# A change to a kernel

A Trainium2 kernel in Tile for eight cores. Each change is traced through the code before it is run; then its result is given, and at the end why.

## The inputs

From the reference program:

~~~python
kernel_name = 'mk_macaron_d1_jaxref_r8_64c3c9'
_drawn_inputs = setup_float32
def setup_float32(seed: int=0):
    np.random.seed(seed)
    _w = jnp.asarray
    def _L0_attn_setup():
        import jax, jax.numpy as jnp
        import numpy as np
        import math
        DIM = 128
        HEADS = 16
        DIM_K = DIM // HEADS
        SEQ = 256
        def _rope_tables(seq_len, dim):
            pos = jnp.arange(seq_len, dtype=jnp.float32)[:, None]
            freqs = jnp.exp(jnp.arange(0, dim, 2, dtype=jnp.float32) * (-math.log(10000.0) / dim))
            ang = pos * freqs
            return (jnp.cos(ang), jnp.sin(ang))
        def _apply_rope(x, cos, sin):
            even = x[..., ::2]
            odd = x[..., 1::2]
            return jnp.concatenate([even * cos - odd * sin, even * sin + odd * cos], axis=-1)
        key = jax.random.key(0)
        ks = jax.random.split(key, 6)
        B, S, D = (2, SEQ, DIM)
        scale = 1.0 / math.sqrt(D)
        return {'x': jax.random.normal(ks[0], (B, S, D), dtype=jnp.float32), 'wq': jax.random.normal(ks[1], (D, D), dtype=jnp.float32) * scale, 'wk': jax.random.normal(ks[2], (D, D), dtype=jnp.float32) * scale, 'wv': jax.random.normal(ks[3], (D, D), dtype=jnp.float32) * scale, 'wo_w': jax.random.normal(ks[4], (D, D), dtype=jnp.float32) * scale, 'wo_b': jax.random.normal(ks[5], (D,), dtype=jnp.float32) * 0.01}
    _L0_attn_in = _L0_attn_setup()
    def _L0_ffn_setup():
        import jax, jax.numpy as jnp
        import numpy as np
        E = 16
        K = 4
        B, S, H, I = (4, 128, 128, 256)
        key = jax.random.key(0)
        k0, k1, k2, k3 = jax.random.split(key, 4)
        scale = 0.02
        return {'hidden_states': jax.random.normal(k0, (B, S, H), jnp.float32), 'router_w': jax.random.normal(k1, (H, E), jnp.float32) * scale, 'router_b': jnp.zeros((E,), jnp.float32), 'w1': jax.random.normal(k2, (E, H, I), jnp.float32) * scale, 'b1': jnp.zeros((E, I), jnp.float32), 'w2': jax.random.normal(k3, (E, I, H), jnp.float32) * scale, 'b2': jnp.zeros((E, H), jnp.float32)}
    _L0_ffn_in = _L0_ffn_setup()
    _d = {'L0_attn_x': _L0_attn_in['x'], 'L0_attn_wq': _L0_attn_in['wq'], 'L0_attn_wk': _L0_attn_in['wk'], 'L0_attn_wv': _L0_attn_in['wv'], 'L0_attn_wo_w': _L0_attn_in['wo_w'], 'L0_attn_wo_b': _L0_attn_in['wo_b'], 'L0_ffn_router_w': _L0_ffn_in['router_w'], 'L0_ffn_router_b': _L0_ffn_in['router_b'], 'L0_ffn_w1': _L0_ffn_in['w1'], 'L0_ffn_b1': _L0_ffn_in['b1'], 'L0_ffn_w2': _L0_ffn_in['w2'], 'L0_ffn_b2': _L0_ffn_in['b2']}
    _x0 = _d['L0_attn_x']
    _d['L0_attn_x'] = jax.random.normal(jax.random.fold_in(jax.random.key(0), 1), (1, 2048, 128), dtype=_x0.dtype)
    del _x0
    return _d
def setup_float32(seed=0):
    import zlib
    import numpy as np
    out = dict(_drawn_inputs(seed))
    spreads = {'L0_ffn_router_b': (0.0, 0.1), 'L0_ffn_b1': (0.0, 0.8), 'L0_ffn_b2': (0.0, 0.1)}
    factors = {'L0_attn_wo_b': 4.698, 'L0_ffn_w1': 2.998, 'L0_ffn_w2': 2.694}
    for name, (base, spread) in spreads.items():
        noise = np.random.default_rng([zlib.crc32(name.encode()), seed]).standard_normal(out[name].shape)
        drawn = base * np.exp(spread * noise) if base else spread * noise
        out[name] = jnp.asarray(drawn.astype(out[name].dtype))
    for name, factor in factors.items():
        out[name] = (out[name] * factor).astype(out[name].dtype)
    return out
def setup_inputs():
    return {k: jnp.asarray(v).astype(jnp.bfloat16) for k, v in setup_float32(0).items()}
~~~

## The kernel

This version passes the check below.

~~~python
import math
import numpy as np
import concourse.bass as bass
from concourse import mybir
BF = mybir.dt.bfloat16
F32 = mybir.dt.float32
U32 = mybir.dt.uint32
ALU = mybir.AluOpType
ACTF = mybir.ActivationFunctionType
AX = mybir.AxisListType
E, I, H = 16, 256, 128
NH, DK = 16, 8
KC = 128 + NH * 9
LIMIT = 70.0
GROUPS = [list(range(8))]
def input_shard_spec():
    return {"L0_attn_x": (None, ("core_a", "core_b", "hbm"), None)}
def _rope_table():
    pos = np.arange(2048, dtype=np.float32)[:, None]
    freqs = np.exp(np.arange(0, 128, 2, dtype=np.float32) * (-math.log(10000.0) / 128)).astype(np.float32)
    ang = (pos * freqs).astype(np.float32)
    cos, sin = np.cos(ang), np.sin(ang)
    out = np.zeros((8, 128, 2, 256), np.float32)
    for r in range(8):
        for t in range(2):
            rows = r * 256 + 2 * np.arange(128) + t
            for half in range(2):
                out[r, half * 64:(half + 1) * 64, 0, t * 128:(t + 1) * 128] = cos[rows].T
                out[r, half * 64:(half + 1) * 64, 1, t * 128:(t + 1) * 128] = sin[rows].T
    return out.reshape(8, 128, 512)
def _consts():
    ident = np.eye(128, dtype=np.float32)
    mask = np.zeros((128, 4), np.float32)
    mask[np.arange(128), (np.arange(128) // 8) % 4] = 1.0
    iota = np.tile(np.arange(16, dtype=np.uint32), (128, 4)).view(np.float32)
    return np.concatenate([ident, mask, iota], axis=1)
def kernel(tc, ins, outs):
    nc = tc.nc
    ET = mybir.EngineType
    x_in = ins["L0_attn_x"]
    rope_dram = nc.inline_tensor(_rope_table(), name="rope_tab")
    const_dram = nc.inline_tensor(_consts(), name="const_tab")
    from contextlib import ExitStack
    with ExitStack() as ctx:
        P = ctx.enter_context(tc.sbuf_pool(name="persist", bufs=1))
        W = ctx.enter_context(tc.sbuf_pool(name="work", bufs=2))
        HB = ctx.enter_context(tc.sbuf_pool(name="hid", bufs=8))
        SM = ctx.enter_context(tc.sbuf_pool(name="small", bufs=4))
        PB = ctx.enter_context(tc.sbuf_pool(name="probs", bufs=4))
        PSP = ctx.enter_context(tc.psum_pool(name="ps", bufs=1))
        count = [0]
        def bank(b, shape, nm, dt=F32):
            count[0] += 1
            return PSP.tile(shape, dt, name=f"{nm}_{count[0]}", offset=2048 * b)
        x_bf = P.tile([128, 2, H], BF, name="x_bf")
        cst = P.tile([128, 196], F32, name="cst")
        ident = cst[:, 0:128]
        maskj = cst[:, 128:132]
        iota4 = cst[:, 132:196].bitcast(U32).rearrange("p (j e) -> p j e", j=4)
        b1p = P.tile([128, I], BF, name="b1p")
        ind = [P.tile([128, 4, 128], BF, name=f"ind{u}") for u in range(4)]
        warm = P.tile([128, 512], BF, name="warm")
        econ = P.tile([128, 3], F32, name="econ")
        nhalf = P.tile([128, 1], F32, name="nhalf")
        w1 = [P.tile([128, 4, I], BF, name=f"w1_{j}") for j in range(4)]
        w2 = [P.tile([128, 4, I], BF, name=f"w2_{j}") for j in range(4)]
        rw = P.tile([128, E], BF, name="rw")
        rwf = P.tile([128, E], F32, name="rwf")
        identb = P.tile([128, 128], BF, name="identb")
        maskT = P.tile([128, 4, 128], BF, name="maskT")
        rb = P.tile([128, E], BF, name="rb")
        b2r = P.tile([16, H], BF, name="b2r")
        wraw = P.tile([128, 4, 128], BF, name="wraw")
        wob = P.tile([128, H], BF, name="wob")
        rope = P.tile([128, 2, 256], F32, name="rope")
        nc.vector.memset(warm[:], 0.0)
        nc.vector.memset(b1p[:], 0.0)
        nc.gpsimd.memset(nhalf[:], -0.5)
        nc.gpsimd.memset(econ[:], math.e)
        def load_w1(j, eng):
            eng.dma_start(out=w1[j][:], in_=ins["L0_ffn_w1"][4 * j:4 * j + 4, :, :].rearrange("e h i -> h e i"))
        def load_w2(j, eng):
            eng.dma_start(out=w2[j][:], in_=ins["L0_ffn_w2"][4 * j:4 * j + 4, :, :].rearrange("e (p c) h -> p e (c h)", c=2))
        def row(ap, n):
            return ap.rearrange("(o e) -> o e", o=1).broadcast_to([128, n])
        pid = nc.partition_id()
        nc.sync.dma_start(out=x_bf[:], in_=x_in[0, :, :].rearrange("(p t) h -> p t h", t=2))
        nc.scalar.dma_start(out=b1p[0:16, :], in_=ins["L0_ffn_b1"][:, :])
        nc.sync.dma_start(out=cst[:], in_=const_dram[:, :])
        for i, n in enumerate(("wq", "wk", "wv", "wo_w")):
            nc.gpsimd.dma_start(out=wraw[:, i, :], in_=ins["L0_attn_" + n][:, :])
        load_w1(0, nc.sync)
        nc.sync.dma_start(out=rw[:], in_=ins["L0_ffn_router_w"][:, :])
        nc.sync.dma_start(out=rb[:], in_=row(ins["L0_ffn_router_b"][:], E))
        nc.scalar.preload_act_table(ACTF.Gelu)
        load_w1(1, nc.sync)
        load_w1(2, nc.sync)
        load_w2(0, nc.sync)
        nc.sync.dma_start(out=b2r[:], in_=ins["L0_ffn_b2"][:, :])
        load_w1(3, nc.sync)
        load_w2(1, nc.sync)
        load_w2(2, nc.sync)
        load_w2(3, nc.sync)
        nc.vector.tensor_copy(out=identb[:], in_=ident)
        nc.sync.dma_start(out=rope[:].rearrange("p a b -> p (a b)"), in_=rope_dram[bass.ds(pid, 1), :, :].rearrange("o p f -> (o p) f"))
        nc.sync.dma_start(out=wob[:], in_=row(ins["L0_attn_wo_b"][:], H))
        def ind_copy(u):
            nc.scalar.copy(out=ind[u][:], in_=ident[:, 4 * u:4 * u + 4].unsqueeze(2).broadcast_to([128, 4, 128]))
        pool_pid = nc.gpsimd.partition_id()
        pool_slot = [(pool_pid + (i + 1)) % 8 for i in range(7)]
        def warm_up(n, b):
            wps = bank(b, [128, 512], "wps")
            for _ in range(n):
                nc.tensor.matmul(wps[:], lhsT=warm[:, 0:128], rhs=warm[:], start=True, stop=True)
        warm_up(6, 7)
        def ln_stats(src):
            st = SM.tile([128, 6], F32, tag="st", name="st")
            nc.vector.bn_stats(out=st[:], in_=src)
            mv = SM.tile([128, 2], F32, tag="mv", name="mv")
            nc.vector.bn_aggr(out=mv[:], in_=st[:])
            rs = SM.tile([128, 1], F32, tag="rs", name="rs")
            ve = SM.tile([128, 1], F32, tag="ve", name="ve")
            nc.vector.tensor_scalar_add(ve[:], mv[:, 1:2], 1e-5)
            nc.gpsimd.tensor_tensor(out=rs[:], in0=ve[:], in1=nhalf[:], op=ALU.pow)
            return mv, rs
        def ln_apply(src, dst, mv, rs):
            nc.vector.tensor_scalar(out=dst, in0=src, scalar1=mv[:, 0:1], scalar2=rs[:], op0=ALU.subtract, op1=ALU.mult)
        class Moe:
            def __init__(self, t, xs, nm, xT, ps, hps, pos, engs, share=()):
                self.share = share
                self.t, self.xs, self.nm = t, xs, f"{nm}{t}"
                self.ps, self.hps, self.pos = ps, hps, pos
                self.xTf_copy, self.c_copy = engs
                self.hT, self.hp, self.po, self.added, self.pooled = {}, {}, {}, 0, False
                self.xT = xT[:, t * 128:(t + 1) * 128]
                self.acc = [P.tile([128, H], F32, name=f"acc{self.nm}_{k}") for k in range(3)]
            def pre(self):
                mv, rs = ln_stats(self.xs)
                yield
                xn = W.tile([128, H], F32, tag="xn", name="xn")
                ln_apply(self.xs, xn[:], mv, rs)
                yield
                ch = bank(self.ps, [128, 512], "ch")
                pt, pl, pc, pb = ch[:, 0:128], ch[:, 128:144], ch[0:16, 144:272], ch[:, 272:400]
                nc.tensor.transpose(out=pt, in_=xn[:], identity=ident)
                nc.vector.tensor_copy(out=self.xT, in_=pt)
                xTf = W.tile([128, H], F32, tag="xTf", name="xTf")
                self.xTf_copy(out=xTf[:], in_=pt)
                yield
                nc.tensor.matmul(pl, lhsT=xTf[:], rhs=rwf[:], start=True, stop=True)
                lg = SM.tile([128, E], F32, tag="lg", name="lg")
                nc.vector.tensor_tensor(out=lg[:], in0=pl, in1=rb[:], op=ALU.add)
                yield from self.weights(lg[:])
                yield
                nc.tensor.transpose(out=pc, in_=self.cw[:], identity=ident)
                cT = SM.tile([16, 128], BF, tag="cT", name="cT")
                self.c_copy(out=cT[:], in_=pc)
                yield
                nc.tensor.matmul(pb, lhsT=cT[:], rhs=b2r[:], start=True, stop=True)
                pbS = W.tile([128, H], F32, tag="pbS", name="pbS")
                self.c_copy(out=pbS[:], in_=pb)
                self.pool_add(pbS)
                yield
            def weights(self, lg):
                v8 = SM.tile([128, 8], F32, tag="v8", name="v8")
                nc.vector.max(out=v8[:], in_=lg)
                z = SM.tile([128, 3], F32, tag="z", name="z")
                nc.vector.tensor_tensor(out=z[:], in0=v8[:, 1:4], in1=v8[:, 0:1].broadcast_to([128, 3]), op=ALU.subtract)
                ez = P.tile([128, 4], F32, name=f"ez{self.nm}")
                nc.gpsimd.memset(ez[:, 0:1], 1.0)
                nc.gpsimd.tensor_tensor(out=ez[:, 1:4], in0=econ[:], in1=z[:], op=ALU.pow)
                i8 = SM.tile([128, 8], U32, tag="i8", name="i8")
                nc.vector.max_index(out=i8[:], in_max=v8[:], in_values=lg)
                eq = SM.tile([128, 4, E], F32, tag="eq", name="eq")
                nc.vector.tensor_tensor(out=eq[:], in0=iota4, in1=i8[:, 0:4].unsqueeze(2).broadcast_to([128, 4, E]), op=ALU.is_equal)
                yield
                ssum = SM.tile([128, 1], F32, tag="ssum", name="ssum")
                nc.vector.tensor_reduce(out=ssum[:], in_=ez[:], axis=AX.X, op=ALU.add)
                eqw = SM.tile([128, 4, E], F32, tag="eqw", name="eqw")
                nc.vector.tensor_tensor(out=eqw[:], in0=eq[:], in1=ez[:].unsqueeze(2).broadcast_to([128, 4, E]), op=ALU.mult)
                ri = SM.tile([128, 1], F32, tag="ri", name="ri")
                nc.vector.reciprocal(out=ri[:], in_=ssum[:])
                em = SM.tile([128, E], F32, tag="em", name="em")
                nc.vector.tensor_reduce(out=em[:], in_=eqw[:].rearrange("p j e -> p e j"), axis=AX.X, op=ALU.add)
                self.cw = P.tile([128, E], F32, name=f"cw{self.nm}")
                nc.vector.tensor_scalar(out=self.cw[:], in0=em[:], scalar1=ri[:], scalar2=0.5, op0=ALU.mult, op1=ALU.mult)
            def bias(self, u):
                hp = bank(self.hps[u], [128, 2, 4, 128], "hp")
                for c in range(2):
                    nc.tensor.matmul(hp[:, c, :, :], lhsT=b1p[:].rearrange("e (p c) -> e c p", c=2)[:, c, :],
                                     rhs=ind[u][:], start=True, stop=True, skip_group_check=True)
                self.hp[u] = hp
            def l1(self, u):
                if u not in self.hp:
                    self.bias(u)
                hp = self.hp.pop(u)
                for c in range(2):
                    for ee in range(4):
                        wt = w1[u][:, ee, :].rearrange("h (p c) -> h c p", c=2)
                        nc.tensor.matmul(hp[:, c, ee, :], lhsT=wt[:, c, :], rhs=self.xT, start=False, stop=True,
                                         skip_group_check=True)
                hT = HB.tile([128, 2, 4, 128], BF, tag="hT", name="hT")
                nc.scalar.activation(out=hT[:].rearrange("p c e n -> p (c e n)"), in_=hp[:].rearrange("p c e n -> p (c e n)"), func=ACTF.Gelu)
                self.hT[u] = hT
            def l2(self, u):
                hT = self.hT.pop(u)
                po = bank(self.pos[u], [128, 4, H], "po")
                for ee in range(4):
                    for c in range(2):
                        nc.tensor.matmul(po[:, ee, :], lhsT=hT[:, c, ee, :], rhs=w2[u][:, ee, c * 128:(c + 1) * 128],
                                         start=(c == 0), stop=(c == 1))
                self.po[u] = {ee: po[:, ee, :] for ee in range(4)}
            def pool_add(self, what):
                acc = self.acc[2][:]
                nc.gpsimd.tensor_tensor(out=acc, in0=acc if self.pooled else self.xs, in1=what[:], op=ALU.add)
                self.pooled = True
            def by_pool(self, po, cw):
                tmp = W.tile([128, H], F32, tag="tmp", name="tmp")
                nc.scalar.activation(out=tmp[:], in_=po, func=ACTF.Copy, scale=cw)
                self.pool_add(tmp)
            def add(self, u, ees=range(4)):
                po = self.po[u]
                for ee in ees:
                    if ee not in po:
                        continue
                    p, e = po.pop(ee), 4 * u + ee
                    cw = self.cw[:, e:e + 1]
                    if (u, ee) in self.share:
                        self.by_pool(p, cw)
                        continue
                    acc = self.acc[self.added % 2]
                    if self.added < 2:
                        nc.vector.tensor_scalar(out=acc[:], in0=p, scalar1=cw, scalar2=None, op0=ALU.mult)
                    else:
                        nc.vector.scalar_tensor_tensor(out=acc[:], in0=p, scalar=cw, in1=acc[:],
                                                       op0=ALU.mult, op1=ALU.add)
                    self.added += 1
            def merge(self):
                acc = self.acc[self.added % 2]
                nc.vector.tensor_tensor(out=acc[:], in0=acc[:], in1=self.acc[2][:], op=ALU.add)
                self.added += 1
            def add_last(self, u, y, other, send):
                po, (a, b, c) = self.po.pop(u), self.acc
                for ee, acc in ((0, a), (1, b), (2, a), (None, b), (3, a)):
                    if ee == 2:
                        other.final_sum(y[0][:])
                        send(0)
                    if ee is None:
                        nc.vector.tensor_tensor(out=b[:], in0=b[:], in1=c[:], op=ALU.add)
                    else:
                        nc.vector.scalar_tensor_tensor(out=acc[:], in0=po[ee], scalar=self.cw[:, 4 * u + ee:4 * u + ee + 1], in1=acc[:],
                                                       op0=ALU.mult, op1=ALU.add)
                self.final(y[1][:])
            def final(self, dst):
                nc.vector.tensor_tensor(out=dst, in0=self.acc[0][:], in1=self.acc[1][:], op=ALU.add)
        w1c = P.tile([128, E, I], BF, name="w1c")
        rwc = P.tile([128, E], BF, name="rwc")
        rw2 = P.tile([128, E], F32, name="rw2")
        xn2 = [P.tile([128, H], F32, name=f"xn2_{t}") for t in range(2)]
        c_dram = nc.dram_tensor("c_scratch", [E, 128], BF, kind="Internal")
        def fold_biases():
            nc.vector.tensor_tensor(out=rw2[:], in0=rwf[:], in1=rwc[:], op=ALU.subtract)
            nc.vector.tensor_copy(out=rw2[0:1, :], in_=rb[0:1, :])
            yield
            for j in range(4):
                for k in range(2):
                    w = w1[j][:, 2 * k:2 * k + 2, :]
                    nc.vector.tensor_tensor(out=w, in0=w, in1=w1c[:, 4 * j + 2 * k:4 * j + 2 * k + 2, :], op=ALU.subtract)
                nc.sync.dma_start(out=w1[j][0:1, :, :], in_=ins["L0_ffn_b1"][4 * j:4 * j + 4, :].rearrange("(o e) i -> o e i", o=1))
                yield
        class Moe2(Moe):
            def pre(self):
                mv, rs = ln_stats(self.xs)
                yield
                xn = xn2[self.t]
                ln_apply(self.xs[:, 1:H], xn[:, 1:H], mv, rs)
                ch = bank(self.ps, [128, 400], "ch")
                pt, pl, pc, pb = ch[:, 0:128], ch[:, 128:144], ch[0:16, 144:272], ch[:, 272:400]
                nc.tensor.transpose(out=pt, in_=xn[:], identity=ident)
                nc.vector.tensor_copy(out=self.xT, in_=pt)
                xTf = W.tile([128, H], F32, tag="xTf", name="xTf")
                self.xTf_copy(out=xTf[:], in_=pt)
                yield
                nc.tensor.matmul(pl, lhsT=xTf[:], rhs=rw2[:], start=True, stop=True)
                yield from self.weights(pl)
                yield
                nc.tensor.transpose(out=pc, in_=self.cw[:], identity=ident)
                self.cT = P.tile([16, 128], BF, name=f"cT2_{self.t}")
                self.c_copy(out=self.cT[:], in_=pc)
                if self.t == 1:
                    yield
                    nc.tensor.matmul(pb, lhsT=self.cT[:], rhs=b2r[:], start=True, stop=True)
                    pbS = W.tile([128, H], F32, tag="pbS", name="pbS")
                    act(out=pbS[:], in_=pb)
                    self.pool_add(pbS)
                else:
                    nc.sync.dma_start(out=c_dram[:, :], in_=self.cT[:])
                    self.cB = P.tile([128, E, 128], BF, name="cB")
                    nc.sync.dma_start(out=self.cB[:], in_=c_dram[:, :].rearrange("(o e) n -> o e n", o=1).broadcast_to([128, E, 128]))
                    yield
            def l1(self, u):
                hp = bank(self.hps[u], [128, 2, 4, 128], "hp")
                for c in range(2):
                    for ee in range(4):
                        wt = w1[u][:, ee, :].rearrange("h (p c) -> h c p", c=2)
                        nc.tensor.matmul(hp[:, c, ee, :], lhsT=wt[:, c, :], rhs=self.xT, start=True, stop=True)
                hT = HB.tile([128, 2, 4, 128], BF, tag="hT", name="hT")
                nc.scalar.activation(out=hT[:].rearrange("p c e n -> p (c e n)"), in_=hp[:].rearrange("p c e n -> p (c e n)"), func=ACTF.Gelu)
                self.hT[u] = hT
            def scale(self, u, eng, parts=range(2)):
                for i in parts:
                    h = self.hT[u][:, i, :, :]
                    eng.tensor_tensor(out=h, in0=h, in1=self.cB[:, 4 * u:4 * u + 4, :], op=ALU.mult)
            def l2_sum(self, u, first=False, last=False, chunks=(0, 1)):
                if first:
                    self.sum = bank(self.pos[0], [128, H], "posum")
                    nc.tensor.matmul(self.sum[:], lhsT=self.cT[:], rhs=b2r[:], start=True, stop=False)
                hT = self.hT[u]
                for c in chunks:
                    for ee in range(4):
                        nc.tensor.matmul(self.sum[:], lhsT=hT[:, c, ee, :], rhs=w2[u][:, ee, c * 128:(c + 1) * 128],
                                         start=False, stop=(last and c == 1 and ee == 3))
            def final_sum(self, dst):
                nc.vector.tensor_tensor(out=dst, in0=self.sum[:], in1=self.xs, op=ALU.add)
            def l2(self, u, shared=False):
                ees = [ee for ee in range(4) if ((u, ee) in self.share) == shared]
                po = bank((self.shared_bank if shared else self.pos)[u], [128, len(ees), H], "po")
                for i, ee in enumerate(ees):
                    for c in range(2):
                        nc.tensor.matmul(po[:, i, :], lhsT=self.hT[u][:, c, ee, :], rhs=w2[u][:, ee, c * 128:(c + 1) * 128],
                                         start=(c == 0), stop=(c == 1))
                    self.po.setdefault(u, {})[ee] = po[:, i, :]
            def add_shared(self, u):
                for ee in range(4):
                    if (u, ee) in self.share:
                        self.by_pool(self.po[u].pop(ee), self.cw[:, 4 * u + ee:4 * u + ee + 1])
        def step(g, n=1):
            for _ in range(n):
                next(g, None)
        wT = P.tile([128, 6, 128], BF, name="wT")
        def prep_weights(b):
            pw = bank(b, [128, 4, 128], "pw", BF)
            for i in range(4):
                nc.tensor.transpose(out=pw[:, i, :], in_=wraw[:, i, :], identity=identb[:])
            yield
            for i in (1, 0):
                if i == 0:
                    nc.vector.tensor_copy(out=wT[:, 4:6, :], in_=pw[:, 2:4, :])
                    yield
                pt = pw[:, i, :].rearrange("p (e two) -> p two e", two=2)
                copy = (act, dve)[i]
                copy(out=wT[:, 2 * i, :].rearrange("p (two e) -> p two e", two=2), in_=pt)
                if i:
                    nc.vector.tensor_scalar(out=wT[:, 2 * i + 1, 0:64], in0=pt[:, 1, :], scalar1=-1.0, scalar2=None, op0=ALU.mult)
                else:
                    nc.scalar.mul(wT[:, 2 * i + 1, 0:64], pt[:, 1, :], -1.0)
                copy(out=wT[:, 2 * i + 1, 64:128], in_=pt[:, 0, :])
            yield
        x1 = [P.tile([128, H], F32, name=f"x1_{t}") for t in range(2)]
        kv_own = [P.tile([128, KC + 2 * t], BF, name=f"kv_own{t}") for t in range(2)]
        kv_rem = [P.tile([128, 8, KC + 2 * t], BF, name=f"kv_rem{t}") for t in range(2)]
        qmax = P.tile([NH, 1], F32, name="qmax")
        kv_ord = [[P.tile([128, KC], BF, name=f"kv_ord{t}_{i}") for i in range(7)] for t in range(2)]
        qm = [P.tile([128, 4, 128], BF, name=f"qm{t}") for t in range(2)]
        def heads(ap, d):
            return ap.rearrange("p (h d) -> p h d", h=NH)
        qTs = []
        hm = P.tile([128, NH], BF, name="hm")
        with nc.allow_low_precision("0 and 1"):
            nc.vector.tensor_reduce(out=hm[:], in_=heads(ident, 8), axis=AX.X, op=ALU.add)
        def norms(tiles, b, dst):
            sq = W.tile([128, 2, 128], BF, tag="sq", name="sq")
            for i in range(2):
                nc.vector.tensor_tensor(out=sq[:, i, :], in0=tiles[i][:, 0:128], in1=tiles[i][:, 0:128], op=ALU.mult)
            yield
            ps = bank(b, [NH, 256], "norms")
            nc.tensor.matmul(ps[:], lhsT=hm[:], rhs=sq[:].rearrange("p a b -> p (a b)"), start=True, stop=True)
            nc.vector.tensor_reduce(out=dst, in_=ps[:], axis=AX.X, op=ALU.max)
        def qkv(t, cc, qb):
            mv, rs = ln_stats(x1[t][:])
            yield
            xn = W.tile([128, H], BF, tag="xnb", name="xnb")
            ln_apply(x1[t][:], xn[:], mv, rs)
            pt = bank(qb[0], [128, 128], "qkvt", BF)[:]
            nc.tensor.transpose(out=pt, in_=xn[:], identity=identb[:])
            xT2 = W.tile([128, H], BF, tag="xT2", name="xT2")
            nc.vector.tensor_copy(out=xT2[:], in_=pt)
            yield
            pk = bank(qb[0], [128, 3, 128], "kps")
            for ab in range(2):
                nc.tensor.matmul(pk[:, ab, :], lhsT=wT[:, 2 + ab, :], rhs=xT2[:], start=True, stop=True)
            def q_mm():
                pq = bank(qb[1], [128, 2, 128], "qps")
                for ab in range(2):
                    nc.tensor.matmul(pq[:, ab, :], lhsT=wT[:, ab, :], rhs=xT2[:], start=True, stop=True)
                return pq
            if qb[1] != qb[0]:
                pq = q_mm()
            nc.tensor.matmul(pk[:, 2, :], lhsT=xT2[:], rhs=wT[:, 4, :], start=True, stop=True)
            t1 = W.tile([128, 2, 128], F32, tag="t1", name="t1")
            nc.vector.tensor_tensor(out=t1[:], in0=pk[:, 0:2, :], in1=rope[:, :, t * 128:(t + 1) * 128], op=ALU.mult)
            nc.vector.tensor_tensor(out=kv_own[t][:, 0:128], in0=t1[:, 0, :], in1=t1[:, 1, :], op=ALU.add)
            (act, dve)[t](out=heads(kv_own[t][:, 128:KC], 9)[:, :, 0:8], in_=heads(pk[:, 2, :], 8))
            if t == 1:
                yield from norms([kv_own[0], kv_own[1]], qb[0], kv_own[1][0:NH, KC:KC + 1])
            recv = cc.sems[t]
            inc = cc.remote_dma_broadcast_einops(kv_rem[t][:], kv_own[t][:], remote_sem=recv, repeat="R p f -> S p R f")
            cc.wait_inc(recv, inc, acquire=[kv_rem[t][:]])
            if qb[1] == qb[0]:
                yield
                pq = q_mm()
            t2 = W.tile([128, 2, 128], F32, tag="t2", name="t2")
            nc.vector.tensor_tensor(out=t2[:], in0=pq[:], in1=rope[:, :, t * 128:(t + 1) * 128], op=ALU.mult)
            qT = W.tile([128, 128], BF, tag="qT", name="qT")
            nc.vector.tensor_tensor(out=qT[:], in0=t2[:, 0, :], in1=t2[:, 1, :], op=ALU.add)
            nc.vector.tensor_tensor(out=qm[t][:], in0=qT[:].unsqueeze(1).broadcast_to([128, 4, 128]), in1=maskT[:], op=ALU.mult)
            qTs.append(qT)
            if t == 1:
                yield from norms(qTs, qb[0], qmax[:])
            yield
        def reorder(t):
            for i in range(7):
                nc.gpsimd.tensor_copy(out=kv_ord[t][i][:], in_=kv_rem[t][:, bass.ds(pool_slot[i], 1), 0:KC].rearrange("p o f -> p (o f)"))
        scale = 1.0 / math.sqrt(DK)
        att = [P.tile([128, H], BF, name=f"att{t}") for t in range(2)]
        x2 = [P.tile([128, H], F32, name=f"x2_{t}") for t in range(2)]
        xw = [P.tile([128, H], F32, name=f"xw_{t}") for t in range(2)]
        class Attn:
            groups, lag = [], []
            sizes = [2, 2] + 40 * [3] + [2, 2]
            turn = 0
            def __init__(self, qt):
                self.qt = qt
                self.pv = bank(3 + qt, [128, NH, 9], "pv")
                self.n = 0
            def feed(self, src):
                for g in range(4):
                    Attn.groups.append((self, src, g, self.n == 0, self.n == 63))
                    self.n += 1
                while Attn.turn < len(Attn.sizes) and len(Attn.groups) >= Attn.sizes[Attn.turn]:
                    Attn.score_tile()
            @staticmethod
            def score_tile():
                n = Attn.sizes[Attn.turn]
                now, Attn.groups = Attn.groups[:n], Attn.groups[n:]
                sc = bank((0, 5)[Attn.turn % 2], [128, n, 4, 128], "sc")
                Attn.turn += 1
                for i, (at, src, g, _, _) in enumerate(now):
                    rows = slice(32 * g, 32 * g + 32)
                    nc.tensor.matmul(sc[:, i, :, :], lhsT=src[rows, 0:128], rhs=qm[at.qt][rows, :, :], start=True, stop=True)
                pr = PB.tile([128, 12, 128], BF, tag="pr", name="pr")
                nc.scalar.activation(out=pr[:, 0:4 * n, :], in_=sc[:].rearrange("p a b c -> p (a b) c"), func=ACTF.Exp, scale=scale)
                def pv():
                    for i, (at, src, g, first, last) in enumerate(now):
                        for hh in range(4):
                            nc.tensor.matmul(at.pv[:, 4 * g + hh, :], lhsT=pr[:, 4 * i + hh, :], rhs=heads(src[:, 128:KC], 9)[:, 4 * g + hh, :],
                                             start=(first and hh == 0), stop=(last and hh == 3), skip_group_check=True)
                Attn.lag.append(pv)
                if len(Attn.lag) > 2:
                    Attn.lag.pop(0)()
            @staticmethod
            def drain():
                while Attn.lag:
                    Attn.lag.pop(0)()
        FB = ctx.enter_context(tc.sbuf_pool(name="fallback", bufs=1))
        def safe_heads():
            kmax = FB.tile([NH, 1], F32, name="kmax")
            nc.vector.tensor_reduce(out=kmax[:], in_=kv_rem[1][0:NH, :, KC:KC + 1], axis=AX.XY, op=ALU.max)
            ok = FB.tile([NH, 1], F32, name="ok")
            nc.vector.tensor_scalar(out=ok[:], in0=kmax[:], scalar1=qmax[:], scalar2=(LIMIT / scale) ** 2, op0=ALU.mult, op1=ALU.is_lt)
            ones = FB.tile([NH, 128], F32, name="ones")
            nc.vector.memset(ones[:], 1.0)
            ps = bank(4, [128, 1], "safe")
            yield
            nc.tensor.matmul(ps[:], lhsT=ones[:], rhs=ok[:], start=True, stop=True)
            safe = FB.tile([128, 1], mybir.dt.int32, name="safe")
            nc.vector.tensor_copy(out=safe[:], in_=ps[:])
            nc.vector.tensor_scalar(out=unsafe[:], in0=ps[:], scalar1=NH - 0.5, scalar2=None, op0=ALU.is_lt)
            yield
            yield nc.values_load(safe[0:1, 0:1], engines=(ET.DVE, ET.Pool, ET.SP), min_val=0, max_val=NH, skip_runtime_bounds_check_because="a count of heads")
        unsafe = FB.tile([128, 1], U32, name="unsafe")
        att_max = [FB.tile([128, H], BF, name=f"att_max{t}") for t in range(2)]
        q_dram = nc.dram_tensor("q_scratch", [2, 128, 128], BF, kind="Internal")
        k_dram = nc.dram_tensor("k_scratch", [128, 16, 128], BF, kind="Internal")
        w_dram = nc.dram_tensor("w_scratch", [128, 128], BF, kind="Internal")
        wo1 = P.tile([128, 128], BF, name="wo1")
        v_dram = nc.dram_tensor("v_scratch", [128, 16, 128], BF, kind="Internal")
        def fallback(srcs):
            dma = nc.sync.dma_start
            qn = []
            with nc.allow_non_contiguous_dma("a transpose through DRAM"):
                for t in range(2):
                    dma(out=q_dram[t, :, :], in_=qTs[t][:])
                    qb = FB.tile([128, 128], BF, name=f"fqb{t}")
                    dma(out=qb[:], in_=q_dram[t, :, :].rearrange("d q -> q d"))
                    qn.append(FB.tile([128, 128], F32, name=f"fq{t}"))
                    nc.vector.tensor_copy(out=qn[t][:], in_=qb[:])
                for i, src in enumerate(srcs):
                    dma(out=k_dram[:, i, :], in_=src[:, 0:128])
                    vc = FB.tile([128, 128], BF, tag="fvc", name="fvc")
                    nc.vector.tensor_copy(out=heads(vc[:], 8), in_=heads(src[:, 128:KC], 9)[:, :, 0:8])
                    dma(out=v_dram[:, i, :].rearrange("d k -> k d"), in_=vc[:])
            for h in range(NH):
                def row_bc(dram, d, out):
                    dma(out=out, in_=dram[8 * h + d:8 * h + d + 1, :, :].rearrange("o i k -> o (i k)").broadcast_to([128, 2048]))
                k_bc = FB.tile([128, 8, 2048], BF, tag="fbck", name="fbck")
                for d in range(8):
                    row_bc(k_dram, d, k_bc[:, d, :])
                for t in range(2):
                    sc = FB.tile([128, 2048], F32, tag="fsc", name="fsc")
                    for d in range(8):
                        q = qn[t][:, 8 * h + d:8 * h + d + 1]
                        if d == 0:
                            nc.vector.tensor_scalar(out=sc[:], in0=k_bc[:, d, :], scalar1=q, scalar2=None, op0=ALU.mult)
                        else:
                            nc.vector.scalar_tensor_tensor(out=sc[:], in0=k_bc[:, d, :], scalar=q, in1=sc[:], op0=ALU.mult, op1=ALU.add)
                    mx = FB.tile([128, 1], F32, tag="fmx", name="fmx")
                    nc.vector.tensor_reduce(out=mx[:], in_=sc[:], axis=AX.X, op=ALU.max)
                    nc.vector.tensor_scalar(out=sc[:], in0=sc[:], scalar1=mx[:], scalar2=scale, op0=ALU.subtract, op1=ALU.mult)
                    pr = sc
                    nc.gpsimd.tensor_tensor(out=pr[:], in0=econ[:, 0:1].broadcast_to([128, 2048]), in1=sc[:], op=ALU.pow)
                    o = FB.tile([128, 10], F32, tag="fo", name="fo")
                    nc.vector.tensor_reduce(out=o[:, 8:9], in_=pr[:], axis=AX.X, op=ALU.add)
                    for d in range(8):
                        v_bc = FB.tile([128, 2048], BF, tag="fbcv", name="fbcv")
                        row_bc(v_dram, d, v_bc[:])
                        w = FB.tile([128, 2048], F32, tag="fw", name="fw")
                        nc.vector.tensor_tensor(out=w[:], in0=pr[:], in1=v_bc[:], op=ALU.mult)
                        nc.vector.tensor_reduce(out=o[:, d:d + 1], in_=w[:], axis=AX.X, op=ALU.add)
                    nc.vector.reciprocal(out=o[:, 9:10], in_=o[:, 8:9])
                    nc.vector.tensor_scalar(out=att_max[t][:, 8 * h:8 * h + 8], in0=o[:, 0:8], scalar1=o[:, 9:10], scalar2=None, op0=ALU.mult)
            dma(out=w_dram[:, :], in_=wT[:, 5, :])
            bc = FB.tile([128, 128, 128], BF, tag="fbck", name="fbcw")
            dma(out=bc[:].rearrange("p a b -> p (a b)"), in_=w_dram[:, :].rearrange("(o d) e -> o (d e)", o=1).broadcast_to([128, 128 * 128]))
            am = FB.tile([128, H], F32, name="fam")
            nc.vector.tensor_copy(out=am[:], in_=att_max[1][:])
            for d in range(128):
                nc.vector.scalar_tensor_tensor(out=xw[1][:], in0=bc[:, d, :], scalar=am[:, d:d + 1], in1=xw[1][:], op0=ALU.mult, op1=ALU.add)
            nc.vector.memset(wo1[:], 0.0)
            nc.vector.memset(qm[1][:], 0.0)
        def post(qt, at):
            pv = at.pv
            rc = SM.tile([128, NH], F32, tag="rc", name="rc")
            nc.vector.reciprocal(out=rc[:], in_=pv[:, :, 8])
            nc.vector.tensor_tensor(out=heads(att[qt][:], 8), in0=pv[:, :, 0:8], in1=rc[:].unsqueeze(2).broadcast_to([128, NH, DK]), op=ALU.mult)
            if qt == 0:
                nc.vector.copy_predicated(out=att[0][:], mask=unsafe[:].broadcast_to([128, H]), data=att_max[0][:])
            yield
            ps = bank(3 + qt, [128, 512], "wops")
            pt, po = ps[:, 0:64].bitcast(BF), ps[:, 64:192]
            nc.tensor.transpose(out=pt, in_=att[qt][:], identity=identb[:])
            aT = W.tile([128, H], BF, tag="aT", name="aT")
            nc.vector.tensor_copy(out=aT[:], in_=pt)
            yield
            nc.tensor.matmul(po, lhsT=aT[:], rhs=(wT[:, 5, :], wo1[:])[qt], start=True, stop=True)
            nc.vector.tensor_tensor(out=x2[qt][:], in0=po, in1=xw[qt][:], op=ALU.add)
            yield
        ctx.enter_context(tc.manual_schedule(engines={ET.PE, ET.Activation, ET.Pool, ET.SP}))
        act, dve, pcopy = nc.scalar.copy, nc.vector.tensor_copy, nc.gpsimd.tensor_copy
        xT = P.tile([128, 256], BF, name="xT_a")
        mA = Moe(0, x_bf[:, 0, :], "a", xT, 6, (0, 2, 4, 0), (2, 7, 2, 6), (act, act), share=((0, 3), (1, 3), (2, 3)))
        mB = Moe(1, x_bf[:, 1, :], "a", xT, 3, (4, 0, 4, 0), (7, 2, 4, 3), (act, dve))
        gA, gB, pw = mA.pre(), mB.pre(), prep_weights(7)
        with tc.manual_schedule(engines={ET.DVE}):
            ind_copy(0)
            step(gA)
            step(gB)
            ind_copy(1)
            nc.scalar.copy(out=rwf[:], in_=rw[:])
            for u in (2, 3):
                pcopy(out=ind[u][:], in_=ident[:, 4 * u:4 * u + 4].unsqueeze(2).broadcast_to([128, 4, 128]))
            mA.bias(0)
            step(gA)
            step(gB)
            step(gA)
            step(pw)
            mA.l1(0)
            mA.bias(1)
            step(gA)
            mA.l1(1)
            step(pw)
            mA.l1(2)
            step(gA)
            pcopy(out=maskT[:], in_=maskj.unsqueeze(2).broadcast_to([128, 4, 128]))
            for t in range(2):
                nc.gpsimd.memset(kv_own[t][:, 128:], 1.0)
            for t in range(2):
                nc.gpsimd.memset(att_max[t][:], 0.0)
            for t in range(2):
                nc.gpsimd.memset(xn2[t][:, 0:1], 1.0)
            step(pw)
            mA.bias(3)
            mA.l2(0)
            mA.l1(3)
            step(gA)
            mA.add(0)
            mA.l2(1)
            step(gB)
            step(gA)
            mA.add(1)
            mA.l2(2)
            mA.add(2)
            mA.l2(3)
            mB.l1(0)
            mA.add(3)
            mA.merge()
            mA.final(x1[0][:])
            with tc.collective(replica_groups=GROUPS, shared_outs=[kv_rem[0][:], kv_rem[1][:]], sems=2) as cc:
                qA, qB = qkv(0, cc, (6, 5)), qkv(1, cc, (4, 4))
                mB.l1(1)
                step(qA)
                step(gB)
                mB.l1(2)
                step(qA)
                mB.l2(0)
                step(gB)
                step(qA)
                mB.l1(3)
                mB.l2(1)
                mB.l2(2)
                a0 = Attn(0)
                a0.feed(kv_own[0])
                step(gB)
                step(gB)
                mB.l2(3)
                for u in (0, 1, 3, 2):
                    mB.add(u)
                mB.merge()
                reorder(0)
                mB.final(x1[1][:])
                for i in range(7):
                    a0.feed(kv_ord[0][i])
                    step(qB)
                reorder(1)
        nc.gpsimd.tensor_copy(out=wo1[:], in_=wT[:, 5, :])
        nc.gpsimd.memset(w1c[:, 0, 0:1], 0.0)
        nc.sync.dma_start(out=w1c[:], in_=ins["L0_ffn_w1"][:, 0, :].rearrange("(o e) i -> o e i", o=1).broadcast_to([128, E, I]))
        nc.sync.dma_start(out=rwc[:], in_=ins["L0_ffn_router_w"][0:1, :].broadcast_to([128, E]))
        for t in range(2):
            nc.gpsimd.tensor_tensor(out=xw[t][:], in0=x1[t][:], in1=wob[:], op=ALU.add)
        srcs = [kv_own[0], kv_own[1]] + [kv_ord[t][i] for t in range(2) for i in range(7)]
        a0.feed(kv_own[1])
        for i in range(7):
            a0.feed(kv_ord[1][i])
            if i == 1:
                checks = safe_heads()
                step(checks)
            if i == 2:
                step(checks)
            if i == 3:
                safe = next(checks)
            if i == 4:
                with tc.If(safe < NH):
                    fallback(srcs)
        a1 = Attn(1)
        fold = fold_biases()
        xT = P.tile([128, 256], BF, name="xT_b")
        mA = Moe2(0, x2[0][:], "b", xT, 3, (2, 0, 5, 2), (7,), (dve, dve))
        mB = Moe2(1, x2[1][:], "b", xT, 4, (0, 2, 5, 0), (3, 2, 5, 0), (dve, act), share=((1, 2), (1, 3), (2, 3)))
        mB.shared_bank = (None, 6, 3)
        def rest(m, t, at):
            yield from post(t, at)
            for n, _ in enumerate(m.pre()):
                yield
        rA, rB = rest(mA, 0, a0), rest(mB, 1, a1)
        for i, src in enumerate(srcs):
            a1.feed(src)
            if i >= 1:
                step(rA)
            if i in (3, 5, 7, 9, 11):
                step(fold)
        for _ in rA:
            pass
        mA.l1(0)
        Attn.drain()
        y = [P.tile([128, H], BF, name=f"y{t}") for t in range(2)]
        yall = P.tile([128, 8, 2, H], BF, name="yall")
        ctx.enter_context(tc.manual_schedule(engines={ET.DVE}))
        with tc.collective(replica_groups=GROUPS, shared_outs=[yall[:]], sems=2) as cc:
            def send(t):
                inc = cc.remote_dma_broadcast_einops(yall[:, :, t, :], y[t][:], remote_sem=cc.sems[t], repeat="R p f -> S p R f")
                cc.wait_inc(cc.sems[t], inc, acquire=[yall[:, :, t, :]])
            pool, vec = nc.gpsimd, nc.vector
            step(rB)
            mA.l1(1)
            step(rB)
            warm_up(1, 7)
            step(rB)
            mA.l1(2)
            mA.scale(0, pool, (0,))
            step(rB)
            mA.scale(0, vec, (1,))
            mA.scale(1, vec, (0,))
            mA.l1(3)
            mA.l2_sum(0, first=True, chunks=(0,))
            step(rB)
            mA.l2_sum(0, chunks=(1,))
            mA.scale(2, pool, (0,))
            mA.scale(1, vec, (1,))
            mA.scale(2, vec, (1,))
            mB.l1(0)
            step(rB)
            mA.scale(3, vec)
            mB.l1(1)
            mB.l1(2)
            mA.l2_sum(1)
            mB.l1(3)
            step(rB)
            mB.l2(0)
            mB.add(0)
            mB.l2(1)
            step(rB)
            mB.l2(1, shared=True)
            mB.add_shared(1)
            mB.l2(2)
            mA.l2_sum(2)
            mB.l2(3)
            mB.l2(2, shared=True)
            mB.add_shared(2)
            step(rB)
            mB.add(1)
            mB.add(2)
            mA.l2_sum(3, last=True)
            mB.add_last(3, y, mA, send)
            send(1)
        nc.sync.dma_start(out=outs[0][0, :, :].rearrange("(r p t) h -> p r (t h)", r=8, t=2), in_=yall[:].rearrange("p r t h -> p r (t h)"))
~~~

## The check

Each version is built for the chip and then run in the instruction-level simulator with its race detector on. The run must end, and the outputs must be finite and agree with the reference within bounds. A version can fail by a data race, a semaphore race, a deadlock, NaN or inf, wrong values, a read of memory that it has not written, or a refusal by the build. The simulator fills memory that was never written with NaN and refuses most reads of bytes that still belong to an earlier tile. Tile gives a tile its slot at its first write; tiles of one tag take their slots in the order in which the code first writes them, while other ready work may be reordered; a deadlock over slots is found when the kernel is built.

## Change 1, to the kernel above

~~~diff
--- before.py
+++ after.py
@@ -106,8 +106,6 @@
         nc.sync.dma_start(out=wob[:], in_=row(ins["L0_attn_wo_b"][:], H))
         def ind_copy(u):
             nc.scalar.copy(out=ind[u][:], in_=ident[:, 4 * u:4 * u + 4].unsqueeze(2).broadcast_to([128, 4, 128]))
-        pool_pid = nc.gpsimd.partition_id()
-        pool_slot = [(pool_pid + (i + 1)) % 8 for i in range(7)]
         def warm_up(n, b):
             wps = bank(b, [128, 512], "wps")
             for _ in range(n):
@@ -126,7 +124,9 @@
         def ln_apply(src, dst, mv, rs):
             nc.vector.tensor_scalar(out=dst, in0=src, scalar1=mv[:, 0:1], scalar2=rs[:], op0=ALU.subtract, op1=ALU.mult)
         class Moe:
-            def __init__(self, t, xs, nm, xT, ps, hps, pos, engs, share=()):
+            def __init__(self, t, xs, nm, xT, ps, hps, pos, engs, share=(), host=None):
+                self.host = host
+                self.fine = host is not None
                 self.share = share
                 self.t, self.xs, self.nm = t, xs, f"{nm}{t}"
                 self.ps, self.hps, self.pos = ps, hps, pos
@@ -140,13 +140,19 @@
                 xn = W.tile([128, H], F32, tag="xn", name="xn")
                 ln_apply(self.xs, xn[:], mv, rs)
                 yield
-                ch = bank(self.ps, [128, 512], "ch")
-                pt, pl, pc, pb = ch[:, 0:128], ch[:, 128:144], ch[0:16, 144:272], ch[:, 272:400]
+                if self.host is None:
+                    ch = self.ch = bank(self.ps, [128, 512], "ch")
+                    pt = ch[:, 0:128]
+                else:
+                    pt = self.host.ch[:, 272:400]
                 nc.tensor.transpose(out=pt, in_=xn[:], identity=ident)
                 nc.vector.tensor_copy(out=self.xT, in_=pt)
                 xTf = W.tile([128, H], F32, tag="xTf", name="xTf")
                 self.xTf_copy(out=xTf[:], in_=pt)
                 yield
+                if self.host is not None:
+                    ch = bank(self.ps, [128, 512], "ch")
+                pl, pc, pb = ch[:, 128:144], ch[0:16, 144:272], ch[:, 272:400]
                 nc.tensor.matmul(pl, lhsT=xTf[:], rhs=rwf[:], start=True, stop=True)
                 lg = SM.tile([128, E], F32, tag="lg", name="lg")
                 nc.vector.tensor_tensor(out=lg[:], in0=pl, in1=rb[:], op=ALU.add)
@@ -159,6 +165,7 @@
                 nc.tensor.matmul(pb, lhsT=cT[:], rhs=b2r[:], start=True, stop=True)
                 pbS = W.tile([128, H], F32, tag="pbS", name="pbS")
                 self.c_copy(out=pbS[:], in_=pb)
+                yield
                 self.pool_add(pbS)
                 yield
             def weights(self, lg):
@@ -176,12 +183,18 @@
                 yield
                 ssum = SM.tile([128, 1], F32, tag="ssum", name="ssum")
                 nc.vector.tensor_reduce(out=ssum[:], in_=ez[:], axis=AX.X, op=ALU.add)
+                if self.fine:
+                    yield
                 eqw = SM.tile([128, 4, E], F32, tag="eqw", name="eqw")
                 nc.vector.tensor_tensor(out=eqw[:], in0=eq[:], in1=ez[:].unsqueeze(2).broadcast_to([128, 4, E]), op=ALU.mult)
+                if self.fine:
+                    yield
                 ri = SM.tile([128, 1], F32, tag="ri", name="ri")
                 nc.vector.reciprocal(out=ri[:], in_=ssum[:])
                 em = SM.tile([128, E], F32, tag="em", name="em")
                 nc.vector.tensor_reduce(out=em[:], in_=eqw[:].rearrange("p j e -> p e j"), axis=AX.X, op=ALU.add)
+                if self.fine:
+                    yield
                 self.cw = P.tile([128, E], F32, name=f"cw{self.nm}")
                 nc.vector.tensor_scalar(out=self.cw[:], in0=em[:], scalar1=ri[:], scalar2=0.5, op0=ALU.mult, op1=ALU.mult)
             def bias(self, u):
@@ -399,6 +412,8 @@
             nc.tensor.matmul(pk[:, 2, :], lhsT=xT2[:], rhs=wT[:, 4, :], start=True, stop=True)
             t1 = W.tile([128, 2, 128], F32, tag="t1", name="t1")
             nc.vector.tensor_tensor(out=t1[:], in0=pk[:, 0:2, :], in1=rope[:, :, t * 128:(t + 1) * 128], op=ALU.mult)
+            if t == 0:
+                yield
             nc.vector.tensor_tensor(out=kv_own[t][:, 0:128], in0=t1[:, 0, :], in1=t1[:, 1, :], op=ALU.add)
             (act, dve)[t](out=heads(kv_own[t][:, 128:KC], 9)[:, :, 0:8], in_=heads(pk[:, 2, :], 8))
             if t == 1:
@@ -411,8 +426,12 @@
                 pq = q_mm()
             t2 = W.tile([128, 2, 128], F32, tag="t2", name="t2")
             nc.vector.tensor_tensor(out=t2[:], in0=pq[:], in1=rope[:, :, t * 128:(t + 1) * 128], op=ALU.mult)
+            if t == 0:
+                yield
             qT = W.tile([128, 128], BF, tag="qT", name="qT")
             nc.vector.tensor_tensor(out=qT[:], in0=t2[:, 0, :], in1=t2[:, 1, :], op=ALU.add)
+            if t == 0:
+                yield
             nc.vector.tensor_tensor(out=qm[t][:], in0=qT[:].unsqueeze(1).broadcast_to([128, 4, 128]), in1=maskT[:], op=ALU.mult)
             qTs.append(qT)
             if t == 1:
@@ -558,8 +577,8 @@
         ctx.enter_context(tc.manual_schedule(engines={ET.PE, ET.Activation, ET.Pool, ET.SP}))
         act, dve, pcopy = nc.scalar.copy, nc.vector.tensor_copy, nc.gpsimd.tensor_copy
         xT = P.tile([128, 256], BF, name="xT_a")
-        mA = Moe(0, x_bf[:, 0, :], "a", xT, 6, (0, 2, 4, 0), (2, 7, 2, 6), (act, act), share=((0, 3), (1, 3), (2, 3)))
-        mB = Moe(1, x_bf[:, 1, :], "a", xT, 3, (4, 0, 4, 0), (7, 2, 4, 3), (act, dve))
+        mA = Moe(0, x_bf[:, 0, :], "a", xT, 6, (0, 2, 4, 0), (2, 7, 3, 4), (act, act), share=[(1, ee) for ee in range(4)])
+        mB = Moe(1, x_bf[:, 1, :], "a", xT, 7, (0, 2, 0, 2), (4, 2, 3, 7), (act, dve), host=mA)
         gA, gB, pw = mA.pre(), mB.pre(), prep_weights(7)
         with tc.manual_schedule(engines={ET.DVE}):
             ind_copy(0)
@@ -573,60 +592,70 @@
             step(gA)
             step(gB)
             step(gA)
-            step(pw)
             mA.l1(0)
             mA.bias(1)
             step(gA)
             mA.l1(1)
             step(pw)
+            step(pw)
+            step(gB)
             mA.l1(2)
+            step(pw)
             step(gA)
             pcopy(out=maskT[:], in_=maskj.unsqueeze(2).broadcast_to([128, 4, 128]))
             for t in range(2):
                 nc.gpsimd.memset(kv_own[t][:, 128:], 1.0)
-            for t in range(2):
-                nc.gpsimd.memset(att_max[t][:], 0.0)
-            for t in range(2):
-                nc.gpsimd.memset(xn2[t][:, 0:1], 1.0)
-            step(pw)
+            pool_pid = nc.gpsimd.partition_id()
+            pool_slot = [(pool_pid + (i + 1)) % 8 for i in range(7)]
             mA.bias(3)
             mA.l2(0)
             mA.l1(3)
             step(gA)
             mA.add(0)
-            mA.l2(1)
-            step(gB)
-            step(gA)
-            mA.add(1)
             mA.l2(2)
             mA.add(2)
+            mA.l2(1)
+            mA.add(1)
+            step(gA)
+            step(gA)
             mA.l2(3)
-            mB.l1(0)
             mA.add(3)
             mA.merge()
             mA.final(x1[0][:])
+            mB.l1(0)
             with tc.collective(replica_groups=GROUPS, shared_outs=[kv_rem[0][:], kv_rem[1][:]], sems=2) as cc:
-                qA, qB = qkv(0, cc, (6, 5)), qkv(1, cc, (4, 4))
+                qA, qB = qkv(0, cc, (4, 5)), qkv(1, cc, (4, 4))
                 mB.l1(1)
                 step(qA)
                 step(gB)
                 mB.l1(2)
                 step(qA)
-                mB.l2(0)
+                step(qA)
+                step(gB)
+                step(qA)
+                step(gB)
+                step(qA)
                 step(gB)
                 step(qA)
                 mB.l1(3)
-                mB.l2(1)
-                mB.l2(2)
                 a0 = Attn(0)
                 a0.feed(kv_own[0])
                 step(gB)
+                mB.l2(0)
                 step(gB)
+                step(gB)
+                mB.l2(1)
+                mB.l2(2)
                 mB.l2(3)
-                for u in (0, 1, 3, 2):
+                reorder(0)
+                step(gB)
+                for t in range(2):
+                    nc.gpsimd.memset(att_max[t][:], 0.0)
+                for t in range(2):
+                    nc.gpsimd.memset(xn2[t][:, 0:1], 1.0)
+                for u in range(4):
                     mB.add(u)
                 mB.merge()
-                reorder(0)
                 mB.final(x1[1][:])
                 for i in range(7):
                     a0.feed(kv_ord[0][i])
~~~

### Trace

1. The diff, in order.
- `pool_pid`/`pool_slot` move from the preamble to after the `kv_own` memsets (Pool registers).
- `Moe.__init__` gains `host` and `fine`.
- `pre`: with a host, the transpose goes into `self.host.ch[:, 272:400]`, and its own `ch` opens one step later.
- A yield is added before `pool_add(pbS)`.
- `weights` gets three yields under `fine`.
- `qkv` gets three yields for t == 0.
- mA: `pos` (2,7,3,4), share all of u=1. mB: `ps` 7, `hps` (0,2,0,2), `pos` (4,2,3,7), host mA.
- The schedule is reordered; `qA` uses banks (4,5); the `att_max` and `xn2` memsets move after `reorder(0)`.

2. New names. `self.ch` is set in mA's third `pre` step. mB's third step comes after `mA.l1(1)` and two `step(pw)`, so `host.ch` exists. With no host, local `ch` is bound by the chained assignment; with a host, by the later `bank(self.ps, ...)`. The line with `pl, pc, pb` therefore always finds `ch`. `pool_slot` is read only inside `reorder`, first called within the collective, after it is bound. `Moe2` passes no host, so `fine` is False and its step counts stay the same.

3. Generator counts, since a missed step would leave `cw` or `acc[2]` unwritten. gA yields: stats, apply, xTf, mid-weights, after weights, cT, pbS, pool_add = 8. `step(gA)` occurs once, twice around the second `step(gB)`, after `bias(1)`, after `l1(2)`, after `l1(3)`, and twice after `add(1)`: 8. gB has 8 + 3 fine = 11. Steps: 2 early, 1 before `mA.l1(2)`, 1 after the first qA, 3 interleaved, 1 after `a0.feed(kv_own[0])`, 2 around `mB.l2(0)`, 1 after `reorder(0)`: 11. qA: stats, xT2, t1, t2, qT, qm = 6, stepped 6 times. pw: 3 working steps, all before `mA.l1(2)` ends its neighbourhood (third right after it). All counts close.

4. Producers before readers. `mA.add(0)` follows gA step 5, which writes `cw`. `mB.add` follows gB step 8 (`cw`) and step 11 (acc[2] = xs + pbS), so `mB.merge()` reads a written acc[2]. For mA, `add(1)` puts four products through `by_pool`: the first uses `self.xs`, the rest acc; then pbS. `added` counts u=0, 2, 3 = 12, so merge uses acc[0], and final sums acc[0] and acc[1]. Each of the 16 experts is counted once. `a0.feed(kv_own[0])` comes after qA step 6 wrote `qm[0]`, and `kv_own[0]` was written in step 4. `wT` is finished by pw step 3, before qA step 3.

5. Does B's transpose damage A's chunk? Columns 272:400 are A's `pb`, written only in gA step 7. Column reads by B (`self.xT` on DVE, `xTf` on ACT) are traced before it. All accesses are to one tile, so the tracked WAR makes A's `pb` matmul wait for those reads, and B's transpose wait for `lg` reading `pl` in that bank. Bits: per the Trainium skill's PSUM page, a start matmul clears the bank's bits, not its data; `pl` is a complete single-matmul group and nothing in `ch` accumulates across matmuls, so nothing is lost.

6. Banks, mA. hp tiles take 4096 B, two banks: u0 0-1, u1 2-3, u2 4-5, u3 0-1. `bias(3)` needs gelu 0, earlier on ACT. po0 bank 2 and po2 bank 3 need gelu 1, issued long before. po1 bank 7 needs pw's readers: DVE copies in pw steps 1 to 2 and ACT copies in step 3, all traced before. po3 bank 4 needs gelu 2. Bank 6 holds `ch`. No tile's first write precedes an earlier owner's last access in code order.

7. Banks, mB and qA. hp0 0-1 after gelu A3; hp1 2-3 after po A0 and po A2, read by `mA.add(0)` and `add(2)`. B's `ch` bank 7 after po A1, read by the four ACT copies. hp2 0-1 after gelu B0. qA `pt` bank 4 after po A3, read by `mA.add(3)`; pk bank 4 after the xT2 copy; pq bank 5 after hp A2. hp3 2-3 after gelu B1. Closed.

8. Attention overlap. sc turn 0 (n=2) takes 0-1, after gelu B2; turn 1 takes 5-6, after pq (t2, issued) and A's `ch` (last reader the pbS copy, issued). Then po B0 bank 4 after pk, read by t1 and the ACT copy into kv_own. po B1 bank 2 and po B2 bank 3 after gelu B3. po B3 bank 7 after B's `ch`, whose pbS copy was gB step 10. Question: does `a0.pv`, created on bank 3 before po B2, collide? Lag holds two entries after the first feed; the first `pv()` runs on the third score tile, in `a0.feed(kv_ord[0][0])`, after `mB.add(2)` was traced. A slot is taken at the first write, so po B2 comes first and is already read. Turn 2 takes 0-2, after `mB.add(1)`; turn 3 takes 5-7, after `mB.add(3)`; qB's `pt` takes bank 4, after `mB.add(0)`. In the middle, i=2 gives turns 4 and 5 on 0-2 and 5-7, as steady state.

9. In-order cycles. ACT: xTf A, gelu 0, gelu 1, xTf B, gelu 2, pw copies, gelu 3, cT, four tmp copies, pbS, gelu B0... The tag `tmp` has 2 slots, so the third copy waits for the first Pool add. Pool before it has ez work, maskT, memsets and the partition id, none waiting on later ACT work. PE's `pb` A waits for cT and B's DVE copy, both ahead of it. B's `pl` waits for the tmp copies, which need no later PE work.

10. Across cores: `pool_add(pbS)` of B now follows `reorder(0)` on Pool, so `mB.merge()` waits for all peers' first broadcast. That broadcast is traced in qA step 4 and depends on x1[0], and on no receive of `kv_rem`. The second broadcast depends on x1[1], hence on the first receive, never the reverse. DVE's `mB.add` calls precede merge, so PE's turn 2 gets its banks. No cycle. The internals of `wait_inc` are not printed; its order relative to the transfers is kept.

11. Moved Pool work. `att_max` and `xn2[:, 0:1]` are memset before `fallback`, `copy_predicated` and `Moe2.pre`. No new buffers are added; `xn`, `xTf`, `pbS`, `t1`, `qT` keep two uses within two slots, in order. Operands are legal: Pool touches SBUF only, and `by_pool` reads PSUM through ACT.

12. Weighing: the riskiest access is B's transpose in mA's `ch[:, 272:400]`, closed by A's `pb` being in the same tile and traced later, in gA step 7. The po B2/pv share of bank 3 closes through the lag. No fault was found; the forecast is a pass, with the remaining doubt in the unseen collective code and in the register read moved under the manual Pool order.

Verdict before the run: it passes the check (chance of passing: 88 in 100).

### Result

The version passed the check.

## Why change 1 passed

A near version deadlocked:

~~~text
concourse.bass_interp.DeadlockException: Deadlock detected!
Tile sc_22_546 (needed by I-547, InstMatmult from kernel.py::469) is waiting for a slot of tag 'offset=10240 bytes=4096 bufs=1 align_bytes=32' of pool 'ps' (bufs=1); live tiles on the bytes of that tag's free slots: ch_14_467.
If tiles on the same bytes must be live at the same time, give one of them other bytes, for example with offset= or a larger ring window.
Core 0, ins I-548, InstMatmult from kernel.py::469 deadlocked waiting for instruction I-547, InstMatmult from kernel.py::469 to start in instruction I-548
[cut]
~~~

From that version to this one:

~~~diff
--- before.py
+++ after.py
@@ -579,5 +579,5 @@
         xT = P.tile([128, 256], BF, name="xT_a")
         mA = Moe(0, x_bf[:, 0, :], "a", xT, 6, (0, 2, 4, 0), (2, 7, 3, 4), (act, act), share=[(1, ee) for ee in range(4)])
-        mB = Moe(1, x_bf[:, 1, :], "a", xT, 6, (0, 2, 0, 2), (7, 2, 3, 4), (act, dve), host=mA)
+        mB = Moe(1, x_bf[:, 1, :], "a", xT, 7, (0, 2, 0, 2), (4, 2, 3, 7), (act, dve), host=mA)
         gA, gB, pw = mA.pre(), mB.pre(), prep_weights(7)
         with tc.manual_schedule(engines={ET.DVE}):
~~~

The tight place is the score tile of turn 1. `a0.feed(kv_own[0])` emits turns 0 and 1 with n=2; turn 1 takes 4096 B from bank 5, so banks 5 and 6. At that point `gB` has taken 7 of its 11 steps. Step 4 opened B's `ch`; its transpose into `pc` and its `pb` matmul come in steps 9 and 10, after the feed.

With ps 7, `mB` keeps that `ch` on bank 7. Bank 6 then holds only A's `ch`, whose last reader, the `pbS` copy of `gA` step 7, is already issued. Bank 7 is next needed by `mB.l2(3)`, written after `gB` step 10, and then by the n=3 tile of turn 3.

The near version had ps 6. Its message shows exactly that: `sc_22_546` at offset 10240 (bank 5), 4096 bytes, waits while `ch_14_467` is live. Counting the `bank` calls in code order gives number 14 to B's `ch` (A's is 3) and number 22 to the score tile of turn 1, so `ch_14_467` is B's tile. The PE queue is under `manual_schedule`, so the `pc` transpose stands behind the score matmul I-547 and can never free the tile. The rule, that a slot is freed only after its tile's last access, and that PE keeps the code's order, comes from the message and the code. With `ch` on bank 7, `po` for u=0 has to leave that bank, because `mB.l2(0)` is written before `gB` steps 9 and 10; it takes bank 4, and `po` for u=3 takes bank 7 in exchange.

On a chip. No chip run of this version is shown, and a pass in the simulator leaves that open.

The trace in hindsight. The forecast was right, and step 8 decided it: "A's `ch` (last reader the pbS copy, issued)" closes banks 5-6, the place where the near version deadlocks. Step 12 nevertheless ranked another access as the riskiest.

Step 6 is false in "DVE copies in pw steps 1 to 2": step 1 holds only the PE transposes, and the DVE copies are all in step 2. Step 11 is false in "keep two uses": `xTf` is used four times over the kernel and `pbS` three. Step 3 places two `gB` steps "around `mB.l2(0)`"; both come after it. None of these alters the verdict.

Step 10 left `wait_inc` open. As called here, it declares a count that later accesses of the acquired buffers wait for; it holds no engine itself, and its placement in this kernel adds no cycle. The pass also settles, for the simulator, the register read moved on Pool.

To carry over. When matmul work is moved ahead of a generator's remaining steps in a fixed PE order, list each PSUM tile still open at that point and check that no later-allocated tile on its banks is issued before its last access.
